# A change to a kernel

A Trainium2 kernel in Tile for eight cores. Each change is traced through the code before it is run; then its result is given, and at the end why.

## The reference

~~~python
import numpy as np
import jax
import jax.numpy as jnp
def _softmax(x, axis=-1):
    return jax.nn.softmax(x, axis=axis)
def _gelu(x):
    return jax.nn.gelu(x, approximate=True)
def _silu(x):
    return jax.nn.silu(x)
def _sigmoid(x):
    return jax.nn.sigmoid(x)
def _layernorm(x, axis=-1, eps=1e-05):
    m = jnp.mean(x, axis=axis, keepdims=True)
    v = jnp.var(x, axis=axis, keepdims=True)
    return (x - m) / jnp.sqrt(v + eps)
def _scatter_add(tgt, idx, src, axis=0):
    return tgt.at[idx].add(src)
def _segment_sum(src, seg, n):
    return jax.ops.segment_sum(src, seg, n)
kernel_name = 'mk_seq_postln_d1_jaxref_r8_63142f'
def setup_float32(seed: int=0):
    np.random.seed(seed)
    _w = jnp.asarray
    def _L0_attn_setup():
        import jax, jax.numpy as jnp
        import numpy as np
        import math
        N_HEAD = 16
        N_EMBD = 128
        HEAD_D = N_EMBD // N_HEAD
        BASE = 1250
        def rope(Y):
            d = Y.shape[-1]
            t = Y.shape[-2]
            theta = BASE ** (-2.0 * jnp.arange(d // 2, dtype=Y.dtype) / d)
            theta2 = jnp.concatenate([theta, theta], axis=0)
            pos = jnp.arange(1, t + 1, dtype=Y.dtype)
            C = pos[:, None] * theta2[None, :]
            cos, sin = (jnp.cos(C), jnp.sin(C))
            Y2 = jnp.concatenate([-Y[..., d // 2:], Y[..., :d // 2]], axis=-1)
            return Y * cos + Y2 * sin
        key = jax.random.key(0)
        ks = jax.random.split(key, 9)
        s = 0.02
        x = jax.random.normal(ks[0], (4, 256, N_EMBD), dtype=jnp.float32)
        Wq = jax.random.normal(ks[1], (N_EMBD, N_EMBD), dtype=jnp.float32) * s
        bq = jnp.zeros((N_EMBD,), dtype=jnp.float32)
        Wk = jax.random.normal(ks[2], (N_EMBD, N_EMBD), dtype=jnp.float32) * s
        bk = jnp.zeros((N_EMBD,), dtype=jnp.float32)
        Wv = jax.random.normal(ks[3], (N_EMBD, N_EMBD), dtype=jnp.float32) * s
        bv = jnp.zeros((N_EMBD,), dtype=jnp.float32)
        Wo = jax.random.normal(ks[4], (N_EMBD, N_EMBD), dtype=jnp.float32) * s
        bo = jnp.zeros((N_EMBD,), dtype=jnp.float32)
        return {'x': x, 'Wq': Wq, 'bq': bq, 'Wk': Wk, 'bk': bk, 'Wv': Wv, 'bv': bv, 'Wo': Wo, 'bo': bo}
    _L0_attn_in = _L0_attn_setup()
    def _L0_ffn_setup():
        import jax, jax.numpy as jnp
        import numpy as np
        key = jax.random.key(0)
        k1, k2, k3 = jax.random.split(key, 3)
        B, S, D, E, H = (4, 256, 128, 8, 128)
        x = jax.random.normal(k1, (B, S, D), dtype=jnp.float32)
        Wg = jax.random.normal(k2, (D, E), dtype=jnp.float32) / np.sqrt(D)
        We = jax.random.normal(k3, (E, D, H), dtype=jnp.float32) / np.sqrt(D)
        be = jnp.zeros((E, H), dtype=jnp.float32)
        return {'x': x, 'Wg': Wg, 'We': We, 'be': be}
    _L0_ffn_in = _L0_ffn_setup()
    _d = {'L0_attn_x': _L0_attn_in['x'], 'L0_attn_Wq': _L0_attn_in['Wq'], 'L0_attn_bq': _L0_attn_in['bq'], 'L0_attn_Wk': _L0_attn_in['Wk'], 'L0_attn_bk': _L0_attn_in['bk'], 'L0_attn_Wv': _L0_attn_in['Wv'], 'L0_attn_bv': _L0_attn_in['bv'], 'L0_attn_Wo': _L0_attn_in['Wo'], 'L0_attn_bo': _L0_attn_in['bo'], 'L0_ffn_Wg': _L0_ffn_in['Wg'], 'L0_ffn_We': _L0_ffn_in['We'], 'L0_ffn_be': _L0_ffn_in['be']}
    _x0 = _d['L0_attn_x']
    _d['L0_attn_x'] = jax.random.normal(jax.random.fold_in(jax.random.key(0), 1), (16, 512, 128), dtype=_x0.dtype)
    del _x0
    return _d
def reference_float32(L0_attn_x, L0_attn_Wq, L0_attn_bq, L0_attn_Wk, L0_attn_bk, L0_attn_Wv, L0_attn_bv, L0_attn_Wo, L0_attn_bo, L0_ffn_Wg, L0_ffn_We, L0_ffn_be):
    def _L0_attn_ref(x, Wq, bq, Wk, bk, Wv, bv, Wo, bo):
        import jax, jax.numpy as jnp
        import numpy as np
        import math
        N_HEAD = 16
        N_EMBD = 128
        HEAD_D = N_EMBD // N_HEAD
        BASE = 1250
        def rope(Y):
            d = Y.shape[-1]
            t = Y.shape[-2]
            theta = BASE ** (-2.0 * jnp.arange(d // 2, dtype=Y.dtype) / d)
            theta2 = jnp.concatenate([theta, theta], axis=0)
            pos = jnp.arange(1, t + 1, dtype=Y.dtype)
            C = pos[:, None] * theta2[None, :]
            cos, sin = (jnp.cos(C), jnp.sin(C))
            Y2 = jnp.concatenate([-Y[..., d // 2:], Y[..., :d // 2]], axis=-1)
            return Y * cos + Y2 * sin
        b, t, _ = x.shape
        def split_heads(y):
            return y.reshape(b, t, N_HEAD, HEAD_D).transpose(0, 2, 1, 3)
        q = split_heads(x @ Wq.T + bq)
        k = split_heads(x @ Wk.T + bk)
        v = split_heads(x @ Wv.T + bv)
        q, k = (rope(q), rope(k))
        scale = math.sqrt(HEAD_D)
        att = jnp.einsum('bhqd,bhkd->bhqk', q, k) / scale
        mask = jnp.tril(jnp.ones((t, t), dtype=bool))
        att = jnp.where(mask, att, -jnp.inf)
        att = jax.nn.softmax(att, axis=-1)
        y = jnp.einsum('bhqk,bhkd->bhqd', att, v)
        y = y.transpose(0, 2, 1, 3).reshape(b, t, N_EMBD)
        return y @ Wo.T + bo
    def _L0_ffn_ref(x, Wg, We, be):
        import jax, jax.numpy as jnp
        import numpy as np
        B, S, D = x.shape
        E = Wg.shape[1]
        T = B * S
        xf = x.reshape(T, D)
        gates = jax.nn.softmax(xf @ Wg, axis=-1)
        top_g, top_i = jax.lax.top_k(gates, 2)
        top_g = top_g / jnp.sum(top_g, axis=-1, keepdims=True)
        tok = jnp.arange(T)
        dispatch = jnp.zeros((E, T), dtype=gates.dtype)
        for i in range(2):
            dispatch = dispatch.at[top_i[:, i], tok].add(top_g[:, i])
        y = jnp.einsum('td,edh->eth', xf, We) + be[:, None, :]
        out = jnp.einsum('et,eth->th', dispatch, y)
        return out.reshape(B, S, -1)
    x = L0_attn_x
    x = _layernorm(x + _L0_attn_ref(x, L0_attn_Wq, L0_attn_bq, L0_attn_Wk, L0_attn_bk, L0_attn_Wv, L0_attn_bv, L0_attn_Wo, L0_attn_bo), axis=-1)
    x = _layernorm(x + _L0_ffn_ref(x, L0_ffn_Wg, L0_ffn_We, L0_ffn_be), axis=-1)
    return x
_drawn_inputs = setup_float32
def setup_float32(seed=0):
    import zlib
    import numpy as np
    out = dict(_drawn_inputs(seed))
    spreads = {'L0_attn_bq': (0.0, 0.8),
     'L0_attn_bk': (0.0, 0.8),
     'L0_attn_bv': (0.0, 0.1),
     'L0_attn_bo': (0.0, 0.1),
     'L0_ffn_be': (0.0, 0.1)}
    factors = {'L0_attn_Wq': 8.0, 'L0_attn_Wk': 5.692}
    for name, (base, spread) in spreads.items():
        noise = np.random.default_rng([zlib.crc32(name.encode()), seed]).standard_normal(out[name].shape)
        drawn = base * np.exp(spread * noise) if base else spread * noise
        out[name] = jnp.asarray(drawn.astype(out[name].dtype))
    for name, factor in factors.items():
        out[name] = (out[name] * factor).astype(out[name].dtype)
    return out
def setup_inputs():
    return {k: jnp.asarray(v).astype(jnp.bfloat16) for k, v in setup_float32(0).items()}
def reference(**inputs):
    out = reference_float32(**{k: v.astype(jnp.float32) for k, v in inputs.items()})
    return jax.tree.map(lambda v: v.astype(jnp.bfloat16), out)
~~~

## The kernel

This version passes the check below. Parts that the changes do not touch are left out, as marked.

~~~python
import numpy as np
import ml_dtypes
from collections import deque
from contextlib import ExitStack
import concourse.bass as bass
from concourse import mybir
BF = mybir.dt.bfloat16
F32 = mybir.dt.float32
AF = mybir.ActivationFunctionType
OP = mybir.AluOpType
AX = mybir.AxisListType
ET = mybir.EngineType
bf16 = ml_dtypes.bfloat16
def input_shard_spec():
    return {"L0_attn_x": (("core_a", "core_b", "hbm"), None, None)}
def _consts():
    c = {}
    I = np.eye(128, dtype=np.float32)
    R = np.zeros((128, 128), np.float32)
    for h in range(16):
        for d in range(8):
            if d < 4:
                R[h * 8 + d + 4, h * 8 + d] = -1.0
            else:
                R[h * 8 + d - 4, h * 8 + d] = 1.0
    C = I - 1.0 / 128
    row0 = np.zeros((128, 128), np.float32)
    row0[0] = 1.0
    c["mats"] = np.concatenate([I, R], 1).astype(bf16)
    c["mats2"] = np.concatenate([C, np.zeros((128, 8)), np.full((128, 1), 1 / 128, np.float32), row0], 1).astype(bf16)
    theta = 1250.0 ** (-2.0 * np.arange(4) / 8)
    pos = np.arange(1, 513)
    ang = theta[:, None].astype(np.float32) * pos[None, :].astype(np.float32)
    cos = np.tile(np.cos(ang), (32, 1))
    sin = np.tile(np.sin(ang), (32, 1))
    s = 1 / np.sqrt(8.0)
    cs = np.stack([cos * s, sin * s, cos, sin], 1).astype(bf16)
    c["cs"] = np.stack([cs[:, :, :256], cs[:, :, 256:]], 0)
    km = np.zeros((128, 16), np.float32)
    for p in range(128):
        km[p, p // 8] = 1
    c["km"] = km
    return c
def kernel(tc, ins, outs):
    nc = tc.nc
    K = _consts()
    x, out = ins["L0_attn_x"], outs[0]
    d_mats = nc.inline_tensor(K["mats"], name="c_mats")
    d_mats2 = nc.inline_tensor(K["mats2"], name="c_mats2")
    d_cs = nc.inline_tensor(K["cs"], name="c_cs")
    d_km = nc.inline_tensor(K["km"], name="c_km")
    W = {k: ins["L0_attn_" + k] for k in ("Wq", "Wk", "Wv", "Wo", "bq", "bk", "bv", "bo")}
    with ExitStack() as es:
        cp = es.enter_context(tc.sbuf_pool(name="const", bufs=1))
        wk = es.enter_context(tc.sbuf_pool(name="work", bufs=5))
        sm = es.enter_context(tc.sbuf_pool(name="small", bufs=5))
        pp = es.enter_context(tc.sbuf_pool(name="ptiles", bufs=20))
        M_BUFS = {"m": 2, "l": 1, "s": 2}
        LO, HI = 1e-30, 1e30
        U = [(0, 0, (0, 1)), (0, 1, (0, 1)), (1, 0, (0, 1)), (1, 1, (0,)), (1, 1, (1,))]
        ps_s = es.enter_context(tc.psum_pool(name="ps_s", bufs=2))
        ps_o = es.enter_context(tc.psum_pool(name="ps_o", bufs=1))
        ps_m = es.enter_context(tc.psum_pool(name="ps_m", bufs=2))
        ps_l = es.enter_context(tc.psum_pool(name="ps_l", bufs=1))
        mats = cp.tile([128, 256], BF, name="mats")
        ident, rotm = mats[:, 0:128], mats[:, 128:256]
        M = cp.tile([128, 265], BF, name="M")
        cen, row0 = M[:, 0:128], M[:, 137:265]
        xsA = cp.tile([128, 4, 2, 128], BF, name="xsA")
        xs = [xsA[:, u] for u in range(4)]
        w_sb = {k: cp.tile([128, 128], BF, name="w" + k) for k in ("Wq", "Wk", "Wv", "Wo")}
        cs = [cp.tile([128, 4, 256], BF, name=f"cs{i}") for i in range(2)]
        km = cp.tile([128, 16], F32, name="km")
        we = cp.tile([128, 8, 128], BF, name="we")
        bcol = {k: cp.tile([128, 1], BF, name="c" + k) for k in ("bq", "bk", "bv", "bo")}
        beS = cp.tile([128, 2, 128], BF, name="beS")
        def ldx(eng, u):
            eng.dma_start(out=xs[u], in_=x[u // 2, (u % 2) * 256:(u % 2) * 256 + 256].rearrange("(t p) d -> p t d", p=128))
        def ldb(eng, k):
            eng.dma_start(out=bcol[k][:], in_=W[k].rearrange("(p o) -> p o", o=1))
        nc.sync.dma_start(out=mats[:], in_=d_mats[:, :])
        nc.scalar.dma_start(out=w_sb["Wq"][:], in_=W["Wq"][:, :])
        ldx(nc.sync, 0)
        nc.scalar.dma_start(out=w_sb["Wk"][:], in_=W["Wk"][:, :])
        ldb(nc.sync, "bq")
        ldb(nc.scalar, "bk")
        nc.scalar.preload_act_table_set("natural_log_exp_and_others")
        nc.sync.dma_start(out=cs[0][:], in_=d_cs[0])
        nc.sync.dma_start(out=km[:], in_=d_km[:, :])
        nc.sync.dma_start(out=w_sb["Wv"][:], in_=W["Wv"][:, :])
        ldx(nc.sync, 1)
        nc.sync.dma_start(out=cs[1][:], in_=d_cs[1])
# ... lines 93 to 95 left out
        nc.sync.dma_start(out=M[:, 128:136], in_=ins["L0_ffn_Wg"][:, :])
        nc.sync.dma_start(out=w_sb["Wo"][:], in_=W["Wo"][:, :])
        ldb(nc.sync, "bv")
        ldb(nc.sync, "bo")
        xall = cp.tile([128, 8, 1024], BF, name="xall")
        rsA = cp.tile([128, 8, 16], F32, name="rsA")
        fl = cp.tile([128, 8], F32, name="fl")
        flall = cp.tile([128, 8, 8], F32, name="flall")
        nc.gpsimd.memzero(fl[:])
        va = [cp.tile([128, 2, 16, 9], BF, name=f"va{u}") for u in range(4)]
        kM = [cp.tile([128, 16, 256], BF, name=f"kM{u}") for u in range(4)]
        epsc = cp.tile([128, 2], F32, name="epsc")
        onesm = cp.tile([128, 512], BF, name="onesm")
        nc.vector.memset(onesm[:], 1.0)
        nc.vector.memset(epsc[:, 0:1], 1e-5)
        nc.vector.memset(epsc[:, 1:2], 1e-10)
# ... lines 112 to 114 left out
        nc.gpsimd.memset(va[1][:], 1.0)
        nc.gpsimd.memset(va[3][:], 1.0)
        nc.gpsimd.dma_start(out=we[:], in_=ins["L0_ffn_We"].rearrange("e d h -> d e h"))
        nc.gpsimd.memzero(beS[:])
        for i in range(2):
            nc.gpsimd.dma_start(out=beS[8 * i:8 * i + 8, i, :], in_=ins["L0_ffn_be"][:, :])
        dr = es.enter_context(tc.tile_pool(name="dram", bufs=1, space=bass.MemoryType.DRAM))
        kc = dr.tile([128, 256], BF, name="kc")
        kd = dr.tile([128, 4096], BF, name="kd")
        kd_diag = bass.AP(kd[:].tensor, kd[:].offset, [[8 * 4096 + 256, 16], [4096, 8], [1, 256]])
        d_disp = [dr.tile([16, 128], BF, name=f"d_disp{i}") for i in range(3)]
        dispB = [cp.tile([128, 16, 128], BF, name=f"dispB{i}") for i in range(3)]
        dpad = [cp.tile([128, 128], BF, name=f"dpad{i}") for i in range(5)]
        for t in dpad:
            nc.gpsimd.memzero(t[:])
        brow = cp.tile([128, 138], BF, name="brow")
        nc.gpsimd.memzero(brow[:])
        wqT = cp.tile([128, 256], BF, name="wqT")
        wkT = cp.tile([128, 256], BF, name="wkT")
        wvT = cp.tile([128, 128], BF, name="wvT")
        woM = cp.tile([128, 138], BF, name="woM")
        brot = cp.tile([128, 2], F32, name="brot")
        bres = cp.tile([128, 1], F32, name="bres")
        csg = cp.tile([128, 8], F32, name="csg")
        xT = [cp.tile([128, 256], BF, name=f"xT{u}") for u in range(4)]
        qT = [cp.tile([128, 256], BF, name=f"qT{u}") for u in range(4)]
        oT = [cp.tile([128, 256], BF, name=f"oT{i}") for i in range(4)]
        res = [cp.tile([128, 2, 128], BF, name=f"res{i}") for i in range(4)]
        every = [cp.tile([128, 8, 256], BF, name=f"every{i}") for i in range(4)]
        def mk(u, heads, kb):
            b, H, qts = U[u]
            qs = [q for q in qts if 2 * H + q >= kb]
            w = 128 * len(qs)
            n = 1024 // w
            return [(u, [(h, kb, i * w, w) for i, h in enumerate(heads[g:g + n])]) for g in range(0, len(heads), n)]
        lo, hi = list(range(8)), list(range(8, 16))
        S = []
        for u, hd, kbs in ((0, lo, (0, 1)), (0, hi, (0, 1)), (1, lo, (0, 1)), (2, lo, (0, 1)), (2, hi, (0, 1)),
                           (1, hi, (0, 1)), (1, lo, (2, 3)), (1, hi, (2, 3)),
                           (3, lo, (2, 0, 1)), (3, hi, (2, 0, 1)), (4, lo, (3, 0, 1, 2)), (4, hi, (3, 0, 1, 2))):
            for kb in kbs:
                S += mk(u, hd, kb)
        clk = {"PE": 1.7, "ACT": 0.0, "DVE": 3.0, "SP": 0.0, "Pool": 0.0}
        exps = [0]
        def free_act():
            return exps[0] >= len(S) and clk["ACT"] + 0.4 < clk["DVE"] + 0.3
        m_live = {"m": [], "l": [], "s": []}
        late = []
        have = {('q', 0), ('k', 0)}
        def mt(shape, dt=F32, nm="m", tag="m"):
            if exps[0] >= len(S) and use_s(tag):
                tag = "s"
            lv = m_live[tag]
            n = M_BUFS[tag]
            assert len(lv) < n or not lv[-n]
            lv.append(True)
            if tag == "s":
                return (tag, len(lv) - 1), ps_s.tile(shape, dt, name=nm, tag="sc")
            return (tag, len(lv) - 1), (ps_m if tag == "m" else ps_l).tile(shape, dt, name=nm, tag=tag)
        m_time = {}
        def tag_time(tag, cnt=1):
            t = 0.0
            lv = m_live[tag]
            for i in range(cnt):
                j = len(lv) + i - M_BUFS[tag]
                if j >= 0:
                    if lv[j]:
                        return None
                    t = max(t, m_time.get((tag, j), 0.0))
            return t
        def use_s(tag):
            a, b = tag_time(tag), tag_time("s")
            return a is None or (b is not None and b < a)
        def mfree(ix):
            m_live[ix[0]][ix[1]] = False
        def wprep(k, dst, n, act, tag="m"):
            ix, p = mt([128, 512], tag=tag)
            nc.tensor.matmul(p[:, :n], w_sb[k][:], mats[:, :n], start=True, stop=True)
            if act:
                nc.scalar.copy(dst[:], p[:, :n])
            else:
                nc.vector.tensor_copy(out=dst[:], in_=p[:, :n])
            mfree(ix)
        def prep_late():
            yield "PE", 0.15, 1
            ix, p = mt([128, 512])
            nc.tensor.matmul(p[:, :137], w_sb["Wo"][:], M[:, :137], start=True, stop=True)
            nc.tensor.matmul(p[:, 256:264], onesm[:, :128], M[:, 128:136], start=True, stop=True)
            yield "DVE", 0.3, 0
            nc.vector.tensor_copy(out=woM[:, :137], in_=p[:, :137])
            nc.vector.tensor_copy(out=csg[:], in_=p[:, 256:264])
            mfree(ix)
            yield "PE", 0.25, 1
            ix, p = mt([128, 512])
            nc.tensor.matmul(p[:1, :137], bcol["bo"][:], M[:, :137], start=True, stop=False)
            nc.tensor.matmul(p[:1, :137], bcol["bv"][:], woM[:, :137], start=False, stop=True)
            nc.tensor.matmul(p[:, 256:257], cen, bcol["bo"][:], start=True, stop=False)
            nc.tensor.matmul(p[:, 256:257], woM[:, 0:128], bcol["bv"][:], start=False, stop=True)
            yield "DVE", 0.3, 0
            nc.vector.tensor_copy(out=brow[:1, :137], in_=p[:1, :137])
            nc.vector.tensor_copy(out=bres[:], in_=p[:, 256:257])
            mfree(ix)
            late.append(True)
        def xpose_pe(w):
            ix, p = mt([128, 2, 128], BF, "mt")
            for i in range(2):
                nc.tensor.transpose(p[:, i], xs[w][:, i], ident)
            return ix, p
        def xpose_dve(w, ixp):
            ix, p = ixp
            nc.vector.tensor_copy(out=xT[w][:], in_=p[:].rearrange("a b c -> a (b c)"))
            mfree(ix)
        def rope_mm(w, src):
            ix, p = mt([128, 2, 256])
            for r in range(2):
                nc.tensor.matmul(p[:, r], src[:, r * 128:(r + 1) * 128], xT[w][:], start=True, stop=True)
            return ix, p
        def rope_dve(w, ixp, dst, bk, bi, ci):
            ix, p = ixp
            t = wk.tile([128, 2, 256], BF, name="ropet")
            for r in range(2):
                bias = bcol[bk][:] if r == 0 else brot[:, bi:bi + 1]
                nc.vector.scalar_tensor_tensor(t[:, r], p[:, r], bias, cs[w % 2][:, ci + r], op0=OP.add, op1=OP.mult)
            nc.vector.tensor_add(dst, t[:, 0], t[:, 1])
            mfree(ix)
        kk = [cp.tile([128, 256], BF, name=f"kk{w}") for w in range(4)]
        def mask(w, h):
            nc.vector.tensor_scalar(kM[w][:, h], kk[w][:], km[:, h:h + 1], None, op0=OP.mult)
        def masks(w):
            if w == 3:
                clk["SP"] = max(clk["SP"], clk["DVE"]) + 5.5
                nc.sync.dma_start(out=kc[:], in_=kk[w][:])
                nc.sync.dma_start(out=kd_diag, in_=kc[:].rearrange("(h j) c -> h j c", j=8))
                nc.sync.dma_start(out=kM[w][:], in_=kd[:].rearrange("p (h c) -> p h c", c=256))
                return
            for h in range(16):
# ... lines 251 to 254 left out
                q = "Pool" if pool else "SP"
                clk[q] = max(clk[q], clk["DVE"]) + (0.5 if pool else 0.56)
                (nc.gpsimd if pool else nc.sync).dma_start(out=kM[w][8 * h:8 * h + 8, h], in_=kk[w][8 * h:8 * h + 8, :])
        def v_pe(w):
            ix, p = mt([128, 2, 128])
            for kb in range(2):
                nc.tensor.matmul(p[:, kb], xT[w][:, kb * 128:(kb + 1) * 128], wvT[:], start=True, stop=True)
            return ix, p
        def v_dve(w, ixp):
            ix, p = ixp
            nc.vector.tensor_copy(out=va[w][:, :, :, 0:8], in_=p[:].rearrange("p k (h d) -> p k h d", d=8))
            mfree(ix)
        def proj_x(w):
            yield "PE", 0.14, 1
            a = xpose_pe(w)
            yield "DVE", 0.2, 0
            xpose_dve(w, a)
        def proj_q(w):
            yield "PE", 0.27, 1
            pq = rope_mm(w, wqT)
            yield "DVE", 1.1, 0
            rope_dve(w, pq, qT[w][:], "bq", 0, 0)
            have.add(("q", w))
        def proj_k(w):
            yield "PE", 0.27, 1
            pk = rope_mm(w, wkT)
            yield "DVE", 1.1 + (0.8 if w == 2 else 0), 0
            rope_dve(w, pk, kk[w][:], "bk", 1, 2)
            masks(w)
            have.add(("k", w))
        def proj_v(w):
            yield "PE", 0.14, 1
            a = v_pe(w)
            yield "DVE", 0.33, 0
            v_dve(w, a)
        def proj(w):
            yield from proj_x(w)
            if w == 1:
                yield from proj_q(w)
            else:
                yield from proj_k(w)
                yield from proj_q(w)
                yield from proj_v(w)
        def proj_kv(w):
            yield from proj_k(w)
            yield from proj_v(w)
        def guard():
            mm = cp.tile([128, 2], F32, name="gmm")
            rsv = rsA[:].rearrange("p a h -> p (a h)")
            yield "DVE", 0.5, 0
            nc.vector.reduce_max(mm[:, 0:1], rsv, axis=AX.X)
            nc.vector.tensor_reduce(mm[:, 1:2], rsv, op=OP.min, axis=AX.X)
            nc.gpsimd.tensor_scalar(mm[:, 0:1], mm[:, 0:1], HI, None, op0=OP.is_le)
            nc.gpsimd.tensor_scalar(mm[:, 1:2], mm[:, 1:2], LO, None, op0=OP.is_ge)
            nc.gpsimd.tensor_tensor(fl[:, 0:1], mm[:, 0:1], mm[:, 1:2], op=OP.mult)
            with tc.collective(replica_groups=[list(range(8))], shared_outs=[flall[:]], sems=1) as cc:
                (recv,) = cc.sems
                inc = cc.remote_dma_broadcast_einops(flall[:], fl[:], remote_sem=recv, repeat="R p f -> S p R f")
                cc.wait_inc(recv, inc, acquire=[flall[:]])
            yield "DVE", 0.2, 0, True, clk["DVE"] + 6.5
            flm = cp.tile([128, 1], BF, name="flm")
            nc.vector.tensor_reduce(flm[:], flall[:, :, 0], op=OP.min, axis=AX.X)
            yield "PE", 0.1, 1
            ix, p = mt([1, 1])
            nc.tensor.matmul(p[:], flm[:], onesm[:, 0:1], start=True, stop=True)
            yield "DVE", 0.1, 0
            nc.vector.tensor_copy(out=fli[:], in_=p[:])
            mfree(ix)
        fli = cp.tile([1, 1], mybir.dt.int32, name="fli")
        def post(u, tail=False):
# ... lines 325 to 328 left out
            po = po_t[u]
            yield "DVE", 0.3 + 0.16 * nt, 0
            qa = b * 4 + H * 2 + qts[0]
            rs = rsA[:, qa:qa + nt]
            nc.vector.reciprocal(rs, po[:, :, :, 8])
            on = wk.tile([128, 2, 16, 8], BF, name="on")[:, :nt]
            nc.vector.tensor_tensor(on, po[:, :, :, 0:8], rs.unsqueeze(3).to_broadcast([128, nt, 16, 8]), op=OP.mult)
            po_free.append(u)
            if len(po_free) == len(U):
                add_gen(guard(), 9, 0.0)
            yield "PE", 0.07 * nt, 1
            ix, p = mt([128, 2, 128], BF, "mt")
            for i in range(nt):
                nc.tensor.transpose(p[:, i], on[:, i].rearrange("p h d -> p (h d)"), ident)
            yield "DVE", 0.07 + 0.07 * nt, 0
            j = min(u, 3)
            nc.vector.tensor_copy(out=oT[j][:, o0:o0 + 128 * nt], in_=p[:, :nt].rearrange("a b c -> a (b c)"))
            mfree(ix)
            o_done.append(j)
            if nt == 1 and o_done.count(j) < 2:
                return
            yield from ffn(xT[w][:], oT[j][:], 2, dpad[j], res[j], tail, None if tail else j)
            with tc.collective(replica_groups=[list(range(8))], shared_outs=[every[j][:]], sems=1) as cc:
                (recv,) = cc.sems
                inc = cc.remote_dma_broadcast_einops(every[j][:], res[j][:].rearrange("p i d -> p (i d)"), remote_sem=recv, repeat="R p f -> S p R f")
                cc.wait_inc(recv, inc, acquire=[every[j][:]])
            nc.sync.dma_start(out=out.rearrange("(r c) (h p i) d -> c h p r (i d)", c=2, h=2, i=2)[b, H], in_=every[j][:])
        def ffn(xTu, oTu, nt, dp, rs_t, tail=False, j=None):
            B = [128, nt, 8]
            xv = xTu.rearrange("d (p i) -> d i p", i=nt)
            ov = oTu.rearrange("d (p i) -> d i p", i=nt)
            yield "PE", 0.22, {"l": 1}, late
            ir, r = mt([128, nt, 256], tag="l")
            for i in range(nt):
                if i:
                    yield "PE", 0.22, 0
                nc.tensor.matmul(r[:, i, :137], row0, brow[:, :137], start=True, stop=False)
                nc.tensor.matmul(r[:, i, :137], xv[:, i], M[:, :137], start=False, stop=False)
                nc.tensor.matmul(r[:, i, :137], ov[:, i], woM[:, :137], start=False, stop=True)
            yield "PE", 0.13 * nt, 1
            ix, p = mt([128, 512])
            nc.tensor.matmul(p[:, :128 * nt], cen, xv, start=True, stop=False)
            nc.tensor.matmul(p[:, :128 * nt], woM[:, 0:128], ov, start=False, stop=True)
            yield "DVE", 0.55 + 0.35 * nt, 0
            lg = sm.tile([128, 2, 8], F32, name="lg")[:, :nt]
            mean = sm.tile([128, 2], F32, name="mean")[:, :nt]
            st = sm.tile([128, 2, 6], F32, name="st")[:, :nt]
            mv = sm.tile([128, 2, 2], F32, name="mv")[:, :nt]
            for i in range(nt):
                nc.vector.bn_stats(st[:, i], r[:, i, 0:128])
            nc.vector.tensor_copy(out=mean, in_=r[:, :, 136])
            for i in range(nt):
                nc.vector.bn_aggr(mv[:, i], st[:, i])
            nc.vector.tensor_tensor(lg, csg[:].unsqueeze(1).to_broadcast(B), mean.unsqueeze(2).to_broadcast(B), op=OP.mult)
            nc.vector.tensor_tensor(lg, r[:, :, 128:136], lg, op=OP.subtract)
            mfree(ir)
            yield "DVE", 0.15 + 0.2 * nt, 0
            top = sm.tile([128, 2, 8], F32, name="top")[:, :nt]
            rcT = wk.tile([128, 256], BF, name="rcT")
            nc.vector.tensor_scalar(rcT[:, :128 * nt], p[:, :128 * nt], bres[:], None, op0=OP.add)
            mfree(ix)
            for i in range(nt):
                nc.vector.max(top[:, i], lg[:, i])
            rcv = rcT[:, :128 * nt].rearrange("d (i p) -> d i p", i=nt)
            yield "ACT", 0.53, 0
            lnv = sm.tile([128, 2], F32, name="lnv")[:, :nt]
            rstd = sm.tile([128, 2], F32, name="rstd")[:, :nt]
            std = sm.tile([128, 2], F32, name="std")[:, :nt]
            nc.scalar.activation(lnv, mv[:, :, 1], AF.Ln, bias=epsc[:, 0:1])
            nc.scalar.activation(rstd, lnv, AF.Exp, scale=-0.5)
            nc.scalar.activation(std, lnv, AF.Exp, scale=0.5)
            yield "DVE", 0.1 + 0.2 * nt, 0
            e = sm.tile([128, 2, 8], F32, name="e")[:, :nt]
            for i in range(nt):
                nc.vector.tensor_scalar(e[:, i], lg[:, i], top[:, i, 0:1], rstd[:, i:i + 1], op0=OP.subtract, op1=OP.mult)
            yield "ACT", 0.11, 0
            ee = sm.tile([128, 2, 8], F32, name="ee")[:, :nt]
            nc.scalar.activation(ee, e, AF.Exp)
            yield "DVE", 0.95 + 0.14 * nt, 0
            em = sm.tile([128, 2, 8], F32, name="em")[:, :nt]
            den = sm.tile([128, 2], F32, name="den")[:, :nt]
            for i in range(nt):
                nc.vector.scalar_tensor_tensor(em[:, i], lg[:, i], top[:, i, 1:2], ee[:, i], op0=OP.is_ge, op1=OP.mult)
            nc.vector.reduce_sum(den, em, axis=AX.X)
            rden = sm.tile([128, 2], F32, name="rden")[:, :nt]
            nc.vector.reciprocal(rden, den)
            dT = sm.tile([128, 128], BF, name="dT")
            if exps[0] > len(S) - 10:
                j = None
            if j is not None:
                disp = dp[:, 16:16 + 8 * nt].rearrange("p (a b) -> p a b", b=8)
            else:
                disp = sm.tile([128, 2, 8], F32, name="disp")[:, :nt]
            nc.vector.tensor_tensor(disp, em, rden.unsqueeze(2).to_broadcast(B), op=OP.mult)
            nc.vector.tensor_tensor(dp[:, 0:8 * nt].rearrange("p (a b) -> p a b", b=8), disp, std.unsqueeze(2).to_broadcast(B), op=OP.mult)
            if j is not None:
                yield "PE", 0.07, 1
                ix, p = mt([128, 128], BF, "mt")
                nc.tensor.transpose(p[:], dp[:], ident)
                yield "DVE", 0.13, 0
                nc.vector.tensor_copy(out=dT[:], in_=p[:])
                mfree(ix)
                nc.sync.dma_start(out=d_disp[j][:], in_=dT[16:32, :])
                nc.sync.dma_start(out=dispB[j][:], in_=d_disp[j][:].unsqueeze(0).to_broadcast([128, 16, 128]))
                t = max(clk["SP"], clk["DVE"]) + 0.6 + 2.4
                clk["SP"] = t + 0.5
                prod = wk.tile([128, 2, 8, 128], BF, name="prod")
                for i in range(nt):
                    yield "DVE", 0.6, 0, True, t + 4.5
                    nc.vector.tensor_tensor(prod[:, i], rcv[:, i].unsqueeze(1).to_broadcast([128, 8, 128]), dispB[j][:, 8 * i:8 * i + 8], op=OP.mult)
                yield "PE", 0.4, {"l": 1}
                ix, acc = mt([128, nt, 128], tag="l")
                for i in range(nt):
                    if i:
                        yield "PE", 0.4, 0
                    nc.tensor.matmul(acc[:, i], rcv[:, i], ident, start=True, stop=False)
                    nc.tensor.matmul(acc[:, i], dT[:], beS[:, i], start=False, stop=False)
                    for ex in range(8):
                        if ex == 4:
                            yield "PE", 0.27, 0
                        nc.tensor.matmul(acc[:, i], prod[:, i, ex], we[:, ex], start=False, stop=(ex == 7))
                yield from ffn_end(nt, ix, acc, mv, rs_t)
                return
            prod = wk.tile([128, 2, 8, 128], BF, name="prod")
            pend = []
            on_act = []
            def dve_prod():
                ix, p, i, eh = pend.pop(0)
                if eh < 0:
                    nc.vector.tensor_copy(out=dT[:], in_=p[:])
                elif on_act.pop(0):
                    for k in range(4):
                        nc.scalar.activation(prod[:, i, eh * 4 + k], p[:, k], AF.Copy, scale=disp[:, i, eh * 4 + k:eh * 4 + k + 1])
                else:
                    nc.vector.tensor_tensor(prod[:, i, eh * 4:eh * 4 + 4], p[:],
                                            disp[:, i, eh * 4:eh * 4 + 4].unsqueeze(2).to_broadcast([128, 4, 128]), op=OP.mult)
                mfree(ix)
            blocks = [(i, eh) for i in range(nt) for eh in range(2)]
            for j, (i, eh) in enumerate(blocks):
                yield "PE", 0.27, 1
                ix, p = mt([128, 4, 128])
                nc.tensor.matmul(p[:], rcv[:, i], we[:, eh * 4:eh * 4 + 4], start=True, stop=True)
                pend.append((ix, p, i, eh))
                if j == 0:
                    on_act.append(False)
                    yield "DVE", 0.6, 0
                    dve_prod()
                    yield "PE", 0.07, 1
                    ix, p = mt([128, 128], BF, "mt")
                    nc.tensor.transpose(p[:], dp[:], ident)
                    pend.append((ix, p, 0, -1))
                    yield "DVE", 0.13, 0
                    dve_prod()
                else:
# ... lines 483 to 485 left out
                    else:
                        yield "DVE", 0.6, 0
                    dve_prod()
            yield "PE", 0.4, {"l": 1}
            ix, acc = mt([128, nt, 128], tag="l")
            for i in range(nt):
                if i:
                    yield "PE", 0.4, 0
                nc.tensor.matmul(acc[:, i], rcv[:, i], ident, start=True, stop=False)
                nc.tensor.matmul(acc[:, i], dT[:], beS[:, i], start=False, stop=False)
                for ex in range(8):
                    if ex == 4:
                        yield "PE", 0.27, 0
                    nc.tensor.matmul(acc[:, i], ident, prod[:, i, ex], start=False, stop=(ex == 7))
            yield from ffn_end(nt, ix, acc, mv, rs_t)
        def ffn_end(nt, ix, acc, mv, rs_t):
            yield "DVE", 0.35 + 0.28 * nt, 0
            st2 = sm.tile([128, 2, 6], F32, name="st2")[:, :nt]
            mv2 = sm.tile([128, 2, 2], F32, name="mv2")[:, :nt]
# ... lines 505 to 508 left out
            vv = sm.tile([128, 2], F32, name="vv")[:, :nt]
            nc.vector.scalar_tensor_tensor(vv, mv[:, :, 1], 1e-5, mv2[:, :, 1], op0=OP.mult, op1=OP.add)
            yield "ACT", 0.43, 0
            nc.scalar.activation(vv, vv, AF.Ln, bias=epsc[:, 1:2])
            rstd2 = sm.tile([128, 2], F32, name="rstd2")[:, :nt]
            nc.scalar.activation(rstd2, vv, AF.Exp, scale=-0.5)
            yield "DVE", 0.32 * nt, 0
            for i in range(nt):
                nc.vector.tensor_scalar(rs_t[:, i], acc[:, i], mv2[:, i, 0:1], rstd2[:, i:i + 1], op0=OP.subtract, op1=OP.mult)
            mfree(ix)
        pts = {}
        blk = {}
# ... lines 521 to 523 left out
        def emit_scores(n):
            u, s = S[n]
            b, H, qts = U[u]
            sc = ps_s.tile([128, 1024], F32, name="sc")
            q1 = (qts[-1] + 1) * 128
            for h, kb, c0, w in s:
                nc.tensor.matmul(sc[:, c0:c0 + w], kM[b * 2 + kb // 2][:, h, (kb % 2) * 128:(kb % 2) * 128 + 128],
                                 qT[b * 2 + H][:, q1 - w:q1], start=True, stop=True)
            return sc
        def emit_exp(n, sc):
            u, s = S[n]
            b, H, qts = U[u]
            pt = pp.tile([128, 1024], BF, name="pt")
            nc.scalar.activation(pt[:], sc[:], AF.Exp)
            pts[n] = pt
            kb, w = s[0][1], s[0][3]
# ... lines 540 to 543 left out
            if 2 * H + q0 == kb:
                v = pt[:].rearrange("p (c x) -> p c x", x=w)[:, :, 0:128]
                nc.gpsimd.affine_select(out=v, in_=v, pattern=[[0, 1024 // w], [1, 128]], compare_op=OP.is_ge,
                                        fill=0.0, base=0, channel_multiplier=-1)
            out_g = []
            for h, _, _, _ in s:
                for q in qts:
                    if (u, q, h) not in done_g and all((u, q, h, k) in blk for k in range(2 * H + q + 1)):
                        done_g.add((u, q, h))
                        out_g.append((u, q, h))
            return out_g
        def emit_pv(g, pe_end):
            u, q, h = g
            b, H, qts = U[u]
            if u not in po_t:
                po_t[u] = ps_o.tile([128, len(qts), 16, 9], F32, name="po")
# ... lines 560 to 571 left out
        gens = []
        def add_gen(g, prio, ready, late_gate=False):
            gens.append([prio, ready, next(g), g])
        with tc.manual_schedule(engines={ET.PE, ET.Activation, ET.DVE}):
            ix, p = mt([128, 512], tag="l")
            for _ in range(5):
                nc.tensor.matmul(p[:], onesm[:, :128], onesm[:], start=True, stop=True)
            mfree(ix)
            wprep("Wq", wqT, 256, True)
            a = xpose_pe(0)
            xpose_dve(0, a)
            wprep("Wk", wkT, 256, True, "s")
            ix, p = mt([128, 512], tag="s")
            nc.tensor.matmul(p[:, 0:1], rotm, bcol["bq"][:], start=True, stop=True)
            nc.tensor.matmul(p[:, 1:2], rotm, bcol["bk"][:], start=True, stop=True)
            nc.vector.tensor_copy(out=brot[:], in_=p[:, :2])
            mfree(ix)
            iq, pq = rope_mm(0, wqT)
            pk = rope_mm(0, wkT)
# ... lines 591 to 594 left out
            tq = wk.tile([128, 2, 256], BF, name="tq")
# ... lines 596 to 613 left out
            N = len(S)
            LAT = 0.22
# ... lines 616 to 624 left out
            def slot_time(k):
                t = 0.0
                for tag, cnt in (k if isinstance(k, dict) else {"m": k}).items():
                    a = tag_time(tag, cnt)
                    if nexp >= N:
                        b = tag_time("s", cnt)
                        a = b if a is None else a if b is None else min(a, b)
                    if a is None:
                        return None
                    t = max(t, a)
                return t
# ... lines 636 to 733 left out
        with tc.If(safe < 128):
# ... lines 735 to 738 left out
            with tc.For_i(0, 16, 1) as bi:
                xb = cp.tile([128, 4, 128], BF, name="s_x")
                nc.sync.dma_start(out=xb[:], in_=xall[:].rearrange("p r (c f) -> p (r c) f", c=2)[:, bass.ds(bi, 1), :].rearrange("p o (t d) -> p (o t) d", d=128))
                xTb = cp.tile([128, 512], BF, name="s_xT")
                qb = cp.tile([128, 512], BF, name="s_q")
                kb_ = cp.tile([128, 512], BF, name="s_k")
                vb = cp.tile([128, 4, 128], BF, name="s_v")
                ob = cp.tile([128, 4, 128], BF, name="s_o")
                oTb = cp.tile([128, 512], BF, name="s_oT")
                kh = cp.tile([128, 512], BF, name="s_kh")
                sb = cp.tile([128, 512], F32, name="s_s")
                pb = cp.tile([128, 512], BF, name="s_p")
                pT = cp.tile([128, 128], BF, name="s_pT")
                tr = cp.tile([128, 2, 256], BF, name="s_t")
                sdp = cp.tile([128, 128], BF, name="s_dp")
                mx = cp.tile([128, 1], F32, name="s_mx")
                sm_ = cp.tile([128, 1], F32, name="s_sm")
                rs_t = [cp.tile([128, 2, 128], BF, name=f"s_r{i}") for i in range(2)]
# ... lines 757 to 777 left out
                for h in range(16):
                    nc.vector.tensor_scalar(kh[:], kb_[:], km[:, h:h + 1], None, op0=OP.mult)
                    for qt in range(4):
# ... lines 781 to 791 left out
                        po_s = ps_o.tile([128, 8], F32, name="po")
# ... lines 793 to 810 left out
~~~

## The check

Each version is built for the chip and then run in the instruction-level simulator with its race detector on. The run must end, and the outputs must be finite and agree with the reference within bounds. A version can fail by a data race, a semaphore race, a deadlock, NaN or inf, wrong values, a read of memory that it has not written, or a refusal by the build. The simulator fills memory that was never written with NaN and refuses most reads of bytes that still belong to an earlier tile. Tile gives a tile its slot at its first write; tiles of one tag take their slots in the order in which the code first writes them, while other ready work may be reordered; a deadlock over slots is found when the kernel is built.

## Change 1, to the kernel above

~~~diff
--- before.py
+++ after.py
@@ -369,41 +369,37 @@
             ix, p = mt([128, 512])
             nc.tensor.matmul(p[:, :128 * nt], cen, xv, start=True, stop=False)
             nc.tensor.matmul(p[:, :128 * nt], woM[:, 0:128], ov, start=False, stop=True)
-            yield "DVE", 0.55 + 0.35 * nt, 0
+            yield "DVE", 0.48 + 0.35 * nt, 0
             lg = sm.tile([128, 2, 8], F32, name="lg")[:, :nt]
-            mean = sm.tile([128, 2], F32, name="mean")[:, :nt]
             st = sm.tile([128, 2, 6], F32, name="st")[:, :nt]
             mv = sm.tile([128, 2, 2], F32, name="mv")[:, :nt]
             for i in range(nt):
                 nc.vector.bn_stats(st[:, i], r[:, i, 0:128])
-            nc.vector.tensor_copy(out=mean, in_=r[:, :, 136])
             for i in range(nt):
                 nc.vector.bn_aggr(mv[:, i], st[:, i])
-            nc.vector.tensor_tensor(lg, csg[:].unsqueeze(1).to_broadcast(B), mean.unsqueeze(2).to_broadcast(B), op=OP.mult)
+            nc.vector.tensor_tensor(lg, csg[:].unsqueeze(1).to_broadcast(B), mv[:, :, 0:1].to_broadcast(B), op=OP.mult)
             nc.vector.tensor_tensor(lg, r[:, :, 128:136], lg, op=OP.subtract)
             mfree(ir)
-            yield "DVE", 0.15 + 0.2 * nt, 0
+            yield "DVE", 0.35 + 0.2 * nt, 0
             top = sm.tile([128, 2, 8], F32, name="top")[:, :nt]
             rcT = wk.tile([128, 256], BF, name="rcT")
             nc.vector.tensor_scalar(rcT[:, :128 * nt], p[:, :128 * nt], bres[:], None, op0=OP.add)
             mfree(ix)
             for i in range(nt):
                 nc.vector.max(top[:, i], lg[:, i])
+            e = sm.tile([128, 2, 8], F32, name="e")[:, :nt]
+            nc.vector.tensor_tensor(e, lg, top[:, :, 0:1].to_broadcast(B), op=OP.subtract)
             rcv = rcT[:, :128 * nt].rearrange("d (i p) -> d i p", i=nt)
-            yield "ACT", 0.53, 0
+            yield "ACT", 0.8, 0
             lnv = sm.tile([128, 2], F32, name="lnv")[:, :nt]
             rstd = sm.tile([128, 2], F32, name="rstd")[:, :nt]
             std = sm.tile([128, 2], F32, name="std")[:, :nt]
             nc.scalar.activation(lnv, mv[:, :, 1], AF.Ln, bias=epsc[:, 0:1])
             nc.scalar.activation(rstd, lnv, AF.Exp, scale=-0.5)
+            ee = sm.tile([128, 2, 8], F32, name="ee")[:, :nt]
+            for i in range(nt):
+                nc.scalar.activation(ee[:, i], e[:, i], AF.Exp, scale=rstd[:, i:i + 1])
             nc.scalar.activation(std, lnv, AF.Exp, scale=0.5)
-            yield "DVE", 0.1 + 0.2 * nt, 0
-            e = sm.tile([128, 2, 8], F32, name="e")[:, :nt]
-            for i in range(nt):
-                nc.vector.tensor_scalar(e[:, i], lg[:, i], top[:, i, 0:1], rstd[:, i:i + 1], op0=OP.subtract, op1=OP.mult)
-            yield "ACT", 0.11, 0
-            ee = sm.tile([128, 2, 8], F32, name="ee")[:, :nt]
-            nc.scalar.activation(ee, e, AF.Exp)
             yield "DVE", 0.95 + 0.14 * nt, 0
             em = sm.tile([128, 2, 8], F32, name="em")[:, :nt]
             den = sm.tile([128, 2], F32, name="den")[:, :nt]
~~~

### Trace

1. The hunk, in its order. The DVE yield before `bn_stats` changes its cost figure from 0.55 to 0.48. The `sm` tile `mean` and its copy from `r[:, :, 136]` (PSUM, tag "l") go. The product that starts `lg` takes `mv[:, :, 0:1].to_broadcast(B)` as its second input. The next DVE yield changes cost. `e` moves up into that DVE block and becomes a broadcast `tensor_tensor` subtract of `top[:, :, 0:1]`, no longer multiplied by `rstd`. The ACT block now also makes `ee[:, i]` with `scale=rstd[:, i:i + 1]`, between `rstd` and `std`. Two yields and the old `e` and `ee` blocks go. No semaphore, DRAM buffer or DMA is touched, and no PSUM tile is added.

2. Operands of the new `lg` product. `csg[:].unsqueeze(1).to_broadcast(B)` is [128, 2, 8] for nt = 2, and `mv[:, :, 0:1]` is [128, 2, 1] with an element step of 2 in the middle dim, broadcast to [128, 2, 8]. Both are F32 in SBUF and both start at partition 0, so the quadrant rule for two SBUF inputs is met. `mv` is written by `bn_aggr(mv[:, i], st[:, i])` for i = 0 and 1 just above the read, in program order, with Tile tracking the dependency. Legal and initialised; what the value means is a separate matter for step 6.

3. Does the moved `e` read written bytes? `top[:, i]` is written by `nc.vector.max` for i = 0, 1 right before, and `lg` by the two `tensor_tensor` calls of the previous block. `top[:, :, 0:1]` is [128, 2, 1] broadcast to B. Column 0 is the largest, as the old line used it too. All inputs are in SBUF and F32, so the subtract is legal on DVE.

4. Is the split exponential the same function? Old: `e = (lg - top0) * rstd`, then `Exp(e)`. New: `e = lg - top0`, then `Exp(rstd * e)`. ScalarE computes func(scale * in + bias), and the Trainium skill's ScalarE page allows a [128,1] per-partition pointer for scale. For i = 0 the scale is `rstd[:, 0:1]`, for i = 1 it is `rstd[:, 1:2]`; each is written by the earlier ACT instruction over both columns. That is a same-engine read after write through a scale operand, which a bare queue would not protect, but Tile tracks tile accesses and emits the wait. The largest entry gives exp(0) = 1 and the rest lie below, so nothing overflows. Algebraically identical, this part holds.

5. Slots and scheduling. Tag `mean` disappears; `e`, `ee`, `lnv`, `rstd`, `std` stay in `sm` with 5 buffers and one tile per call. `e` is now first written before `lnv`, but tags are independent. `mfree(ir)` still comes after the last read of `r` and `mfree(ix)` after the `rcT` read. Could losing two yields break the generator protocol? The next yield is `"DVE", 0.95 + 0.14 * nt, 0`, and `em` there needs `ee`, whose ACT writes are traced before it. The dispatcher lines are left out, but the yields removed request no PSUM tiles (count 0). In the printed lines no consumer is emitted ahead of its producer, and no cycle appears.

6. Is `mv[:, :, 0]` the same number as `r[:, :, 136]`? Constants first: `mats2` is concatenated from `C` (columns 0 to 127), 8 zero columns (128 to 135), a column of 1/128 (136) and `row0` (137 to 264), total 265, which matches `M` being [128, 265]. `cen` is `M[:, 0:128]`, `row0` is `M[:, 137:265]`, and `M[:, 128:136]` receives `Wg`. The DMA loading the rest of M is presumably among the left-out lines 93 to 95; the names and widths of the printed lines fix its layout.

   `C = I - 1.0 / 128`, so x @ C subtracts the row mean from x. Its entries 127/128 and -1/128 are exact in bf16.

   The matmuls into `r[:, i, :137]` are `row0` with `brow`, `xv[:, i]` with `M[:, :137]` and `ov[:, i]` with `woM[:, :137]`. For token row p, with h = x + attention output, columns 0 to 127 are h @ C, that is h minus its mean. Columns 128 to 135 are h @ Wg, not centred. Column 136 is the mean of h. `woM` is Wo.T @ M and `brow` holds bo @ M plus bv @ woM, so those terms are centred in the same columns as well.

7. Then what does `bn_stats(st[:, i], r[:, i, 0:128])` followed by `bn_aggr` give? The variance of the centred row, which equals the variance of h, so `mv[:, :, 1]` remains right. The mean is that of a row that already has its mean removed: zero up to bf16 rounding in `woM` and `brow`. So `mv[:, :, 0:1]` is about 0, whereas the old `mean` held the actual mean of h.

8. What does that do to the gates? The code needs (h - mean) @ Wg = h @ Wg - mean * colsum(Wg). `csg` is `onesm.T @ M[:, 128:136]`, the column sums of Wg. After the change `csg * mv0` is about 0, and `nc.vector.tensor_tensor(lg, r[:, :, 128:136], lg, op=OP.subtract)` yields h @ Wg uncentred. No later line restores the term: `top`, `e`, `em` all come from `lg`. A constant over the experts would cancel in the softmax, but `csg` differs per expert, so it does not cancel.

9. How large is the missing term? x is standard normal over 128 features, so a token's mean has a spread of about 1/sqrt(128) = 0.088. Wg is normal / sqrt(128), so each `csg[e]` is about a unit normal. Each logit, itself about unit size, is off by around 0.09, and the difference between two experts by around 0.12. With eight experts the second and third logits are typically some tenths apart, so a noticeable share of tokens, perhaps a tenth, would select a different second expert at `op0=OP.is_ge` against `top[:, i, 1:2]`. Such a token swaps an expert output of unit size with a gate of several tenths, a change of several tenths in a layernormed output. The others have gates off by a few hundredths. This goes well beyond bf16 rounding, across all four units, since each calls `ffn` from `post`.

10. Does it alter control or finiteness? `den` contains the top entry 1, so `rden` is finite, and `rstd` and `std` come from `mv[:, :, 1]`, unchanged. `guard` reads `rsA` only, so the fallback branch is not newly entered by this change. The output stays finite.

11. Weighing. Operands, order, slots and the exponential rewrite all close. The one fault is certain on every schedule: the mean taken from `bn_aggr` belongs to columns already centred by `C`, so the router loses its mean correction. The forecast is a completed run with finite outputs that differ from the reference; the remaining doubt is only how wide the unstated bounds are.

Verdict before the run: it gives wrong values (chance of passing: 5 in 100).

### Result

The version gave wrong values.

~~~text
AssertionError: relative error 1.089087e-01 > 2e-2
assert 0.10890866902577476 < 0.02
~~~

## Trying a fix

Steps 6 to 8 found it: the relative error of 1.089087e-01 against 2e-2 is the lost `csg` term, since `mv[:, :, 0:1]` is the mean of centred columns. The product must take column 136 of `r`, read directly so that the dropped `mean` copy stays dropped.

~~~diff
--- before.py
+++ after.py
@@ -378,5 +378,5 @@
             for i in range(nt):
                 nc.vector.bn_aggr(mv[:, i], st[:, i])
-            nc.vector.tensor_tensor(lg, csg[:].unsqueeze(1).to_broadcast(B), mv[:, :, 0:1].to_broadcast(B), op=OP.mult)
+            nc.vector.tensor_tensor(lg, csg[:].unsqueeze(1).to_broadcast(B), r[:, :, 136:137].to_broadcast(B), op=OP.mult)
             nc.vector.tensor_tensor(lg, r[:, :, 128:136], lg, op=OP.subtract)
             mfree(ir)
~~~

Column 136 holds the token mean that the old copy took, so `lg` regains its correction. The product has one PSUM input and one SBUF input, and `mfree(ir)` still follows it. The new risk is a broadcast read of PSUM as second input, which no printed line uses, and a smaller error hidden in the rewritten exponential. Yields, slots and scheduling equal those of the run that completed, so both risks are small. Chance of passing: 94 in 100.

The patched version passed the check.

The run confirms that reading the mean from `r[:, :, 136:137]` brings the outputs within bounds, with the rewritten exponential in place; the patched version was not run on a chip. The patch cures the fault. It gives up only taking the mean from `bn_aggr`; the dropped copy, the moved `e` and the removed yields stay. Restoring the `mean` copy would be another place to mend, at the cost of that part of the change.

## Why change 1 failed

The rule that decides the case comes from the code's arithmetic: the router needs h @ Wg - mean * colsum(Wg), with the mean of h before centring. Before the change, the 1/128 column of `M` supplied that mean apart from the centred columns. A chip would compute the same wrong logits, since no checker rule is involved. How much of the error came from swapped experts was not measured.

The trace in hindsight. Steps 6 to 8 decided it, and the run of the patched version bears them out: changing the source of the mean alone was enough. Steps 4 and 5 held too, for the split exponential and the removed yields remain in the version that passes.

One loose phrase in step 9: "across all four units, since each calls `ffn` from `post`". It holds for the four blocks of `xs`, but `U` holds five entries; the two single-tile entries share j = 3, and the first to finish returns early, so `ffn` runs four times from `post`. Nothing depends on it.

The spreads recount: 1/sqrt(128) = 0.088, times sqrt(2) is 0.125. "perhaps a tenth" of tokens was an estimate that no printed run measures. The result settled the doubt about the bounds, for the error was over five times the limit. Step 6 presumed the load of the rest of `M` in left-out lines, and step 5 left the dispatcher unseen.

To carry over. When a change takes a statistic from another source, work out which columns that source was computed over: the variance of a row survives centring, its mean does not.
